# A change to a kernel

A Trainium2 kernel in raw Bass. Each change is traced through the code before it is run; then its result is given, and at the end why.

## The inputs

From the reference program:

~~~python
kernel_name = 'mk_prb_d1_jaxref_r4_76b4dd'
~~~

The reference program's inputs, by name, type and shape:

~~~text
L0_attn_x: float32 [4, 1024, 256]
L0_attn_Wb: float32 [256, 256]
L0_attn_init_A: float32 [256, 16]
L0_attn_init_B: float32 [16, 256]
L0_attn_ln_gamma: float32 [256]
L0_attn_ln_beta: float32 [256]
L0_attn_Wp: float32 [256, 256]
L0_ffn_router_w: float32 [32, 256]
L0_ffn_router_b: float32 [32]
L0_ffn_weights1: float32 [32, 256, 64]
L0_ffn_bias1: float32 [32, 64]
L0_ffn_weights2: float32 [32, 64, 256]
L0_ffn_bias2: float32 [32, 256]
~~~

## The kernel

This version passes the check below.

~~~python
from contextlib import ExitStack
import concourse.bass as bass
from concourse import mybir
from concourse.alu_op_type import AluOpType as ALU
F32 = mybir.dt.float32
BF16 = mybir.dt.bfloat16
I32 = mybir.dt.int32
ACT = mybir.ActivationFunctionType
AX = mybir.AxisListType
P = 128
D = 256
KH = D // P
N = 4096
TILES = N // P
BATCHES = 4
TB = TILES // BATCHES
TG = TB // 2
GT = TG * P
R = 16
CHUNK = 64
CB = TB * P // CHUNK
CG = CB // 2
E = 32
H = 64
ITEMS = 64
CREDIT = 1
CLEARED = 12
RING = 8
MADE = 6
BANKS = 4
EARLY_BASE = 3
QUEUE = 8
LR = 0.01 * 2.0
SCALING = 2.0
EPS = 1e-5
PK = 1 << 12
EARLY = [("ident", P), ("w64", KH * 64), ("rb", E), ("edesc", E), ("wp", KH * D), ("a", KH * R), ("gb", KH * 2)]
LATE = [("eiota", E), ("icol", 1), ("ones", P), ("ntri", P), ("sh", 6 * P), ("blk", P), ("diag", GT),
        ("wpt", KH * D), ("wbt", KH * D), ("atrep", D), ("btrep", KH * P)]
class Count:
    def __init__(self, at):
        self.at, self.k = at, 0
    def __call__(self, k=1):
        self.k += k
        return self.at + self.k
def build(nc, x, early, late, wx, out):
    ctx = ExitStack()
    with ctx:
        def sb(name, shape, dt=F32):
            return ctx.enter_context(nc.sbuf_tensor(name, shape, dt))
        def sem(name):
            return ctx.enter_context(nc.semaphore(name))
        def pair(name):
            return [sem(f"{name}{h}") for h in range(2)]
        xs_dram = nc.dram_tensor("xs_dram", [N, D], F32, kind="Internal").ap()
        y_dram = nc.dram_tensor("y_dram", [ITEMS * P, D], F32, kind="Internal").ap()
        e_sb = sb("e_sb", [P, sum(w for _, w in EARLY)])
        l_sb = sb("l_sb", [P, sum(w for _, w in LATE)])
        col = {}
        for t, names in ((e_sb, EARLY), (l_sb, LATE)):
            at = 0
            for n, w in names:
                col[n] = t[:, at:at + w]
                at += w
        ident, edesc, eiota, icol, ones, blk, diag = (col[k] for k in ("ident", "edesc", "eiota", "icol", "ones", "blk", "diag"))
        w64 = col["w64"].rearrange("p (k c) -> p k c", k=KH)
        wp = col["wp"].rearrange("p (k d) -> p k d", k=KH)
        a_w = col["a"].rearrange("p (k r) -> p k r", k=KH)
        gb = col["gb"].rearrange("p (k c) -> p k c", k=KH)
        wpt = col["wpt"].rearrange("p (k h) -> p k h", k=KH)
        wbt = col["wbt"].rearrange("p (k h) -> p k h", k=KH)
        btrep = col["btrep"].rearrange("p (k c) -> p k c", k=KH)
        shift = [col["sh"][:, i * P:(i + 1) * P] for i in range(6)]
        wpgt = sb("wpgt", [P, KH, D])
        gbn = sb("gbn", [P, KH, 2])
        ws = sb("ws", [2, D])
        bwa = sb("bwa", [P, KH, R])
        g1b1 = sb("g1b1", [P, 2, R])
        at2 = sb("at2", [P, D])
        ones_bf = sb("ones_bf", [P, P], BF16)
        ntri_bf = sb("ntri_bf", [P, P], BF16)
        reset2 = sb("reset2", [P, KH * 2 * R, CB])
        x_all = sb("x_all", [P, TILES, D])
        xn_all = sb("xn_all", [P, TILES, D])
        xt_all = sb("xt_all", [P, TILES // TG, KH, GT])
        aeff = sb("aeff", [P, 2, 2, D])
        beff = sb("beff", [P, 2, KH, P])
        xst = sb("xst", [P, KH, N + P])
        shared = xst[:].rearrange("p k n -> p (k n)")
        used = [0]
        def before_xst(shape):
            size = 1
            for w in shape[1:]:
                size *= w
            view = shared[0:shape[0], used[0]:used[0] + size]
            used[0] += size
            assert used[0] <= KH * (N + P)
            names = "abcd"[:len(shape) - 1]
            return view.rearrange(f"p ({' '.join(names)}) -> p {' '.join(names)}", **dict(zip(names, shape[1:])))
        e_raw = before_xst([P, TILES, R])
        e_all = sb("e_all", [P, BATCHES, TB + 1, R])
        p_all = sb("p_all", [P, BATCHES, TB + 1, R])
        nr = sb("nr", [P, 2, TILES])
        sums = sb("sums", [P, 2, TILES])
        ms = sb("ms", [P, TILES, 2])
        r2 = sb("r2", [P, 2, TILES])
        zero = sb("zero", [P, 512], BF16)
        stats = sb("stats", [P, TB, 6])
        mv = sb("mv", [P, TB, 2])
        nrm = sb("nrm", [P, 4, TB])
        lg = before_xst([P, 3, TB, E])
        oh_all = sb("oh_all", [P, E, TILES], BF16)
        best = sb("best", [P, 2, TB])
        cin = before_xst([P, E, TILES])
        place = before_xst([P, E, TILES])
        squares = shared[:, used[0] - 2 * E * TILES:used[0]].rearrange("p (t d) -> p t d", d=D)
        reset = before_xst([P, E, TILES])
        rt = before_xst([P, 10, E])
        qi = sb("qi", [P, E], I32)
        vi = sb("vi", [P, 4, TILES], I32)
        item = sb("item", [P, 4])
        item_row = sb("item_row", [1, 2 * P], I32)
        tmp2 = before_xst([P, 3, TILES])
        tmp_e = before_xst([P, TILES, R])
        qe = sb("qe", [P, TB, 3, 2 * R])
        macc = sb("macc", [P, KH, 2 * R, CB])
        acc = cin.rearrange("p (k a) (b c) -> p k (a b) c", k=KH, c=CB)
        sraw = sb("sraw", [2, R, CB])
        sacc = sb("sacc", [2, R, CB])
        accm = before_xst([P, KH, 2, P])
        sqb = before_xst([P, 2, KH, P])
        saccm = sb("saccm", [2, 2, P])
        sqa = before_xst([P, 2, D])
        cols = sb("cols", [P, 6, 2])
        dnb = before_xst([P, 2, P])
        midm = before_xst([P, 2, GT])
        WX = KH * H + 1 + D
        w_s = sb("w_s", [P, RING, WX])
        h_s = sb("h_s", [H + 1, RING, P])
        y_s = xn_all[:, 0:RING, :]
        SLOTS, ROOMS = 4, 6
        xs_s = xn_all[:, 0:ROOMS * TG, :].rearrange("p (s t) d -> p s t d", s=ROOMS)
        ps = ctx.enter_context(nc.psum_tensor("ps", [P, 8, 512], F32))
        x_in = [sem(f"x_in{g}") for g in range(TILES // TG)]
        early_in, late_in = sem("early_in"), sem("late_in")
        dv = sem("dv")
        pad_ok, wa_ps, w64_ok, made_ok, g1_ps, g1_ok = (sem(n) for n in ("pad_ok", "wa_ps", "w64_ok", "made_ok", "g1_ps", "g1_ok"))
        var_ok, dev_ok, nr_ok, lg_ps, lg_read, ep_ok, oh_ok = (sem(n) for n in ("var_ok", "dev_ok", "nr_ok", "lg_ps", "lg_read", "ep_ok", "oh_ok"))
        xn_ok, tr_ps, xt_ok = pair("xn_ok"), pair("tr_ps"), pair("xt_ok")
        base_ps, base_added, counted = sem("base_ps"), sem("base_added"), sem("counted")
        rank_ps, item_ok, item_ps, place_ok, row_ok = (sem(n) for n in ("rank_ps", "item_ok", "item_ps", "place_ok", "row_ok"))
        scattered = sem("scattered")
        sq_ok, v2_ok, sd2_ok, eb_ok = sem("sq_ok"), sem("v2_ok"), sem("sd2_ok"), sem("eb_ok")
        sh_ps, q_ok, e_ok, acc_ps, macc_ok, acc_ok, accm_ok = (sem(n) for n in ("sh_ps", "q_ok", "e_ok", "acc_ps", "macc_ok", "acc_ok", "accm_ok"))
        at_ps, sqa_ok, sqb_ok, cb_ps, cb_ok, nsq_ps, nsq_ok = (sem(n) for n in ("at_ps", "sqa_ok", "sqb_ok", "cb_ps", "cb_ok", "nsq_ps", "nsq_ok"))
        tn_ok, nb_ps, beff_ok, aeff_ok, mid_ps, mid_ok = (sem(n) for n in ("tn_ok", "nb_ps", "beff_ok", "aeff_ok", "mid_ps", "mid_ok"))
        o_ps, o_read = pair("o_ps"), pair("o_read")
        xs_in = [sem(f"xs_in{g}") for g in range(TILES // TG)]
        xst_ps, xst_a, xst_v = sem("xst_ps"), sem("xst_a"), sem("xst_v")
        w_in, h_ps, h_ok, y_ps, y_ok = ([sem(f"{n}{s}") for s in range(RING)] for n in ("w_in", "h_ps", "h_ok", "y_ps", "y_ok"))
        y_out = pair("y_out")
        added = [sem(f"added{s}") for s in range(QUEUE)]
        stored = sem("stored")
        tr = [ps[:, 2 * s:2 * s + 2, :] for s in range(SLOTS)]
        lgp = [ps[:, 4 + i, :].rearrange("p (t c) -> p t c", t=TB) for i in range(2)]
        wa = ps[:, 6, 0:KH * R].rearrange("p (k r) -> p k r", k=KH)
        g1p = ps[:, 7, 0:2 * R].rearrange("p (k r) -> p k r", k=2)
        wsp = ps[0:2, 7, 256:512]
        rank = ps[:, 4:6, :].rearrange("p b n -> p (b n)")
        total = ps[:, 6:8, :].rearrange("p b n -> p (b n)")
        rowp = ps[0:1, 4, 0:256]
        shp = [ps[:, h, 0:TG * 96].rearrange("p (t g c) -> p t g c", t=TG, g=3) for h in range(2)]
        sp_ = ps[0:2, 0, :]
        accp = ps[:, 2:4, :]
        atp = [ps[:, 0, 0:D], ps[:, 1, 0:D]]
        cbp, nsqp = ps[:, 1, 256:258], ps[:, 1, 258:260]
        nbp = [ps[:, 2 + h, 384:512] for h in range(2)]
        midp = [ps[:, 2, :], ps[:, 3, :]]
        midp = [midp, [ps[:, 6, :], ps[:, 7, :]]]
        pairp = [ps[:, 4 + q, :].rearrange("p (t d) -> p t d", t=2) for q in range(4)]
        def bank_of(pair):
            return pair % 4 if pair < TB else pair % 2
        op = [ps[:, 4 + t // 2, (t % 2) * D:(t % 2 + 1) * D] for t in range(TB)]
        hp = [ps[0:H, s % BANKS, 0:P] for s in range(RING)]
        yp = [ps[:, BANKS + s % BANKS, 0:D] for s in range(RING)]
        x_v = x.rearrange("(t p) d -> p t d", p=P)
        out_v = out.rearrange("(t p) d -> p t d", p=P)
        xs_v = xs_dram.rearrange("(t p) d -> p t d", p=P)
        y_v = y_dram.rearrange("(i p) d -> p i d", p=P)
        ROUNDS = ITEMS // RING
        HALF = RING // 2
        def group(b, h):
            return bass.ds(b * TB + h * TG, TG)
        GATHER_ORDER = [*range(2 * TB, TILES), *range(0, 2 * TB)]
        def gathered(t):
            at = GATHER_ORDER.index(t)
            return added[at % QUEUE], 16 * (at // QUEUE + 1)
        block = ctx.enter_context(nc.Block())
        @block.sync
        def _(sync):
            for free in (*y_ps, *y_ok):
                sync.sem_inc(free, CREDIT)
            for g in range(TILES // TG):
                sync.dma_start(x_all[:, g * TG:(g + 1) * TG, :], x_v[:, g * TG:(g + 1) * TG, :]).then_inc(x_in[g], 16)
                if g == 4:
                    sync.dma_start(l_sb[:], late).then_inc(late_in, 16)
            def experts_of(i):
                _, values = nc.values_load_multi_w_load_instructions(
                    item_row[0:1, bass.ds(i * RING, RING)], engines=[mybir.EngineType.SP], min_val=0, max_val=E - 1,
                    skip_runtime_bounds_check_because="the routing's minimum with E - 1 bounds them")
                return values
            def load_weights(i, s, expert):
                sync.wait_ge(y_ps[s], CREDIT + i)
                sync.dma_start(w_s[:, s], wx[bass.ds(expert, 1)].rearrange("e p c -> p (e c)")).then_inc(w_in[s], 16)
            def store_half(i, q):
                for s in range(q * HALF, (q + 1) * HALF):
                    sync.wait_ge(y_ok[s], CREDIT + i + 1)
                sync.dma_start(y_v[:, bass.ds(i * RING + q * HALF, HALF), :], y_s[:, q * HALF:(q + 1) * HALF, :]).then_inc(y_out[q], 16)
            sync.wait_ge(row_ok, 1)
            experts = experts_of(0)
            for s in range(RING):
                load_weights(0, s, experts[s])
            sync.wait_ge(scattered, 16 * TILES)
            sync.wait_ge(acc_ps, 2)
            for g in range(TILES // TG):
                if g == 4:
                    sync.wait_ge(acc_ps, 3)
                if g >= ROOMS:
                    sync.wait_ge(xst_ps, g - ROOMS + 1)
                sync.dma_start(xs_s[:, g % ROOMS], xs_v[:, g * TG:(g + 1) * TG, :]).then_inc(xs_in[g], 16)
            with sync.Fori(1, ROUNDS) as i:
                experts = experts_of(i)
                for q in range(2):
                    for s in range(q * HALF, (q + 1) * HALF):
                        load_weights(i, s, experts[s])
                    store_half(i - 1, q)
            for q in range(2):
                store_half(ROUNDS - 1, q)
            for g in (4, 5, 0, 1, 2, 3, 6, 7):
                if g < 4:
                    for t in range(g * TG, (g + 1) * TG):
                        sync.wait_ge(*gathered(t))
                else:
                    sync.wait_ge(o_read[g % 2], g // 2 + 1)
                sync.dma_start(out_v[:, g * TG:(g + 1) * TG, :], x_all[:, g * TG:(g + 1) * TG, :]).then_inc(stored, 16)
            sync.wait_ge(stored, 16 * (TILES // TG))
        @block.gpsimd
        def _(pool):
            clear = [(h_s[H:H + 1], 1.0),
                     (zero[:], 0.0), (p_all[:, :, 0], 0.0), (e_all[:, :, TB], 0.0), (qe[:, :, 0, R:], 0.0),
                     (macc[:, :, :, 0:1], 0.0), (sraw[:, :, 0:1], 0.0), (reset2[:], 1.0),
                     (reset2[:, :, 0:1], 0.0), (reset[:], 1.0), (reset[:, :, 0:1], 0.0), (ones_bf[:], 1.0)]
            for i, (what, value) in enumerate(clear):
                nc.gpsimd.memset(what, value).then_inc(pad_ok, 1)
                pool.wait_ge(pad_ok, i + 1)
            pool.wait_ge(early_in, 16)
            pool.wait_ge(late_in, 16)
            made = [nc.gpsimd.tensor_scalar(wpgt[:, k], wpt[:, k], gb[:, k, 0:1], None, ALU.mult) for k in range(KH)]
            made += [nc.gpsimd.tensor_scalar(gbn[:, :, 0], gb[:, :, 0], -1.0, None, ALU.mult),
                     nc.gpsimd.tensor_copy(gbn[:, :, 1], gb[:, :, 1]),
                     nc.gpsimd.tensor_scalar(at2[:], col["atrep"], SCALING, None, ALU.mult),
                     nc.gpsimd.tensor_copy(ntri_bf[:], col["ntri"])]
            for m in made:
                m.then_inc(made_ok, 1)
            pool.wait_ge(place_ok, 1)
            for t in range(TILES):
                pool.indirect_dma_start(xs_dram, bass.IndirectOffsetOnAxis(vi[:, 1, t:t + 1], axis=0),
                                        xn_all[:, t, :], None).then_inc(scattered, 16)
            pool.wait_ge(beff_ok, 6)
            for h in range(2):
                pool.wait_ge(o_ps[h], 2)
            nc.gpsimd.memset(xst[:, :, N:], 0.0).then_inc(pad_ok, 1)
            for q in range(2):
                pool.wait_ge(y_out[q], CREDIT + 16 * ROUNDS)
            for h in range(2):
                pool.wait_ge(o_read[h], 2)
            for at, t in enumerate(GATHER_ORDER):
                if at >= QUEUE:
                    pool.wait_ge(added[at % QUEUE], 16 * (at // QUEUE))
                pool.indirect_dma_start(x_all[:, t, :], None, y_dram, bass.IndirectOffsetOnAxis(vi[:, 3, t:t + 1], axis=0),
                                        compute_op=ALU.add).then_inc(added[at % QUEUE], 16)
        @block.scalar
        def _(act):
            act.dma_start(e_sb[:], early).then_inc(early_in, 16)
            def deviation(b):
                act.wait_ge(var_ok, b + 1)
                nc.scalar.activation(nrm[:, 1], nrm[:, 0], ACT.Sqrt).then_inc(dev_ok, 1)
            def keep_logits(b):
                act.wait_ge(lg_read, b + 1)
                nc.scalar.activation(e_raw[:, b * TB:(b + 1) * TB], lgp[b % 2][:, :, E:E + R], ACT.Copy)
                nc.scalar.activation(p_all[:, b, 1:], lgp[b % 2][:, :, E + R:], ACT.Copy).then_inc(ep_ok, 1)
            def keep_transposes(b, h):
                act.wait_ge(tr_ps[h], b + 1)
                nc.scalar.activation(xt_all[:, 2 * b + h, 1], tr[h][:, 1], ACT.Copy).then_inc(xt_ok[h], 1)
            def sum_squares(b, tiles):
                for t in tiles:
                    last = nc.scalar.activation(squares[:, t], xn_all[:, b * TB + t], ACT.Square, accum_out=sums[:, 1, b * TB + t:b * TB + t + 1])
                return last
            def second_deviation(b0, b1):
                act.wait_ge(v2_ok, 1 if b0 == 0 else 2)
                nc.scalar.activation(ms[:, b0 * TB:b1 * TB, 1], tmp2[:, 2, b0 * TB:b1 * TB], ACT.Sqrt).then_inc(sd2_ok, 1)
            deviation(0)
            for b in range(BATCHES):
                act.wait_ge(nr_ok, b + 1)
                for h in range(2):
                    for t in range(b * TB + h * TG, b * TB + (h + 1) * TG):
                        last = nc.scalar.activation(xn_all[:, t], x_all[:, t], ACT.Identity, bias=nr[:, 1, t:t + 1],
                                                    scale=nr[:, 0, t:t + 1], accum_out=sums[:, 0, t:t + 1])
                    last.then_inc(xn_ok[h], 1)
                    if h == (b == 0) and b + 1 < BATCHES:
                        deviation(b + 1)
                keep_transposes(b, 0)
                if b:
                    act.wait_ge(sq_ok, b)
                sum_squares(b, range(0, TG))
                keep_transposes(b, 1)
                if b == 1:
                    act.wait_ge(pad_ok, CLEARED)
                if b:
                    keep_logits(b - 1)
                if b == 2:
                    act.wait_ge(g1_ps, 1)
                    nc.scalar.activation(g1b1[:], g1p, ACT.Copy)
                    nc.scalar.activation(ws[:], wsp, ACT.Copy).then_inc(g1_ok, 1)
                act.wait_ge(xn_ok[1], b + 1)
                sum_squares(b, range(TG, TB)).then_inc(sq_ok, 1)
                if b == 2:
                    second_deviation(0, 2)
            keep_logits(BATCHES - 1)
            def updates(b):
                for h in range(2):
                    act.wait_ge(q_ok, 2 * b + h + 1)
                    nc.scalar.activation(qe[:, h * TG:(h + 1) * TG, 1:3, R:], shp[h][:, :, 1:3, R:], ACT.Copy).then_inc(e_ok, 1)
                if b == 1:
                    second_deviation(2, BATCHES)
                act.wait_ge(acc_ps, b + 1)
                if b:
                    act.wait_ge(acc_ok, b)
                for k in range(KH):
                    nc.scalar.activation(macc[:, k, :, 1:], accp[:, k, 0:(CB - 1) * 2 * R].rearrange("p (c r) -> p r c", r=2 * R), ACT.Copy)
                nc.scalar.activation(sraw[:, :, 1:], sp_[:, 0:(CB - 1) * 2 * R].rearrange("p (c r) -> p r c", r=2 * R)[:, 0:R, :],
                                     ACT.Copy).then_inc(macc_ok, 1)
                act.wait_ge(acc_ok, b + 1)
                for k in range(KH):
                    nc.scalar.activation(accm[:, k].rearrange("p h (r c) -> p h r c", c=CG),
                                         acc[:, k, 0:R, :].rearrange("p r (h c) -> p h r c", c=CG), ACT.Copy)
                nc.scalar.activation(saccm[:].rearrange("p h (r c) -> p h r c", c=CG),
                                     sacc[:].rearrange("p r (h c) -> p h r c", c=CG), ACT.Copy).then_inc(accm_ok, 1)
                for h in range(2):
                    act.wait_ge(at_ps, 2 * b + h + 1)
                    if b:
                        act.wait_ge(cb_ok, b)
                    nc.scalar.activation(sqa[:, h], atp[h], ACT.Square, accum_out=cols[:, 0, h:h + 1]).then_inc(sqa_ok, 1)
                act.wait_ge(nsq_ok, b + 1)
                nc.scalar.activation(cols[:, 3], cols[:, 2], ACT.Sqrt, scale=LR * LR).then_inc(tn_ok, 1)
            for b in range(3):
                updates(b)
            for g in range(TILES // TG):
                act.wait_ge(xst_ps, g + 1)
                nc.scalar.activation(xst[:, 1, g * GT:(g + 1) * GT], tr[g % SLOTS][:, 1], ACT.Copy).then_inc(xst_a, 1)
            with act.Fori(0, ROUNDS) as i:
                for s in range(RING):
                    act.wait_ge(h_ps[s], i + 1)
                    nc.scalar.activation(h_s[0:H, s], hp[s], ACT.Relu, bias=w_s[0:H, s, KH * H:KH * H + 1]).then_inc(h_ok[s], 1)
            updates(3)
        @block.vector
        def _(dve):
            for free in y_out:
                dve.sem_inc(free, CREDIT)
            vec = nc.vector
            n = Count(0)
            def mine(instruction):
                instruction.then_inc(dv, 1)
                dve.wait_ge(dv, n())
            def norm(b):
                for t in range(TB):
                    if t % TG == 0:
                        dve.wait_ge(x_in[2 * b + t // TG], 16)
                    last = vec.bn_stats(stats[:, t], x_all[:, b * TB + t])
                mine(last)
                for t in range(TB):
                    last = vec.bn_aggr(mv[:, t], stats[:, t])
                mine(last)
                vec.tensor_scalar(nrm[:, 0], mv[:, :, 1], EPS, None, ALU.add).then_inc(var_ok, 1)
                dve.wait_ge(dev_ok, b + 1)
                mine(vec.reciprocal(nrm[:, 2], nrm[:, 1]))
                mine(vec.tensor_tensor(nrm[:, 3], nrm[:, 2], nrm[:, 2], ALU.mult))
                mine(vec.tensor_tensor(nrm[:, 3], nrm[:, 3], nrm[:, 0], ALU.mult))
                mine(vec.tensor_scalar(nrm[:, 3], nrm[:, 3], -0.5, 1.5, ALU.mult, ALU.add))
                now = slice(b * TB, (b + 1) * TB)
                mine(vec.tensor_tensor(nr[:, 0, now], nrm[:, 2], nrm[:, 3], ALU.mult))
                vec.scalar_tensor_tensor(nr[:, 1, now], mv[:, :, 0], -1.0, nr[:, 0, now], ALU.mult, ALU.mult).then_inc(nr_ok, 1)
            def choose(b):
                dve.wait_ge(lg_ps, b + 1)
                wide = lambda row: row.unsqueeze(1).broadcast_to([P, TB, E])
                deep = lambda number: number.unsqueeze(2).broadcast_to([P, TB, E])
                vec.tensor_tensor(lg[:, 0], lgp[b % 2][:, :, 0:E], wide(col["rb"]), ALU.add).then_inc(lg_read, 1)
                dve.wait_ge(lg_read, b + 1)
                mine(vec.tensor_reduce(best[:, 0], lg[:, 0], AX.X, ALU.max))
                mine(vec.tensor_tensor(lg[:, 1], lg[:, 0], deep(best[:, 0]), ALU.is_ge))
                mine(vec.tensor_tensor(lg[:, 2], lg[:, 1], wide(edesc), ALU.mult))
                mine(vec.tensor_reduce(best[:, 1], lg[:, 2], AX.X, ALU.max))
                vec.tensor_tensor(oh_all[:, :, b * TB:(b + 1) * TB].rearrange("p e t -> p t e"), lg[:, 2], deep(best[:, 1]),
                                  ALU.is_equal).then_inc(oh_ok, 1)
            def errors(b0, b1):
                tiles, last_one = slice(b0 * TB, b1 * TB), b1 == BATCHES
                wide = lambda v: v[:, tiles].unsqueeze(2).broadcast_to([P, (b1 - b0) * TB, R])
                mean, raw, work, dev = ms[:, tiles, 0], e_raw[:, tiles], tmp_e[:, tiles], ms[:, tiles, 1]
                dve.wait_ge(sq_ok, b1)
                vec.tensor_scalar(mean, sums[:, 0, tiles], 1.0 / D, None, ALU.mult).then_inc(dv, 1)
                vec.tensor_scalar(tmp2[:, 0, tiles], sums[:, 1, tiles], 1.0 / D, EPS, ALU.mult, ALU.add).then_inc(dv, 1)
                dve.wait_ge(dv, n(2))
                mine(vec.tensor_tensor(tmp2[:, 1, tiles], mean, mean, ALU.mult))
                vec.tensor_tensor(tmp2[:, 2, tiles], tmp2[:, 0, tiles], tmp2[:, 1, tiles], ALU.subtract).then_inc(v2_ok, 1)
                dve.wait_ge(sd2_ok, 1 + last_one)
                mine(vec.reciprocal(r2[:, 0, tiles], dev))
                mine(vec.scalar_tensor_tensor(r2[:, 1, tiles], mean, -1.0, r2[:, 0, tiles], ALU.mult, ALU.mult))
                dve.wait_ge(g1_ok, 1)
                dve.wait_ge(ep_ok, b1)
                vec.tensor_tensor(raw, raw, wide(r2[:, 0]), ALU.mult).then_inc(dv, 1)
                vec.tensor_tensor(work, wide(r2[:, 1]), g1b1[:, 0].unsqueeze(1).broadcast_to([P, (b1 - b0) * TB, R]), ALU.mult).then_inc(dv, 1)
                dve.wait_ge(dv, n(2))
                mine(vec.tensor_tensor(work, raw, work, ALU.add))
                vec.tensor_tensor(e_all[:, b0:b1, 0:TB], work.rearrange("p (b t) r -> p b t r", t=TB),
                                  g1b1[:, 1].unsqueeze(1).unsqueeze(1).broadcast_to([P, b1 - b0, TB, R]), ALU.add).then_inc(eb_ok, 1)
            norm(0)
            dve.wait_ge(early_in, 16)
            dve.wait_ge(wa_ps, 1)
            for k in range(KH):
                vec.tensor_scalar(w64[:, k, E:E + R], wa[:, k], gb[:, k, 0:1], None, ALU.mult)
                last = vec.tensor_scalar(bwa[:, k], wa[:, k], gb[:, k, 1:2], None, ALU.mult)
            last.then_inc(w64_ok, 1)
            for b in range(BATCHES):
                if b + 1 < BATCHES:
                    norm(b + 1)
                for h in range(2):
                    dve.wait_ge(tr_ps[h], b + 1)
                    vec.tensor_copy(xt_all[:, 2 * b + h, 0], tr[h][:, 0]).then_inc(xt_ok[h], 1)
                if b:
                    choose(b - 1)
                if b == 2:
                    errors(0, 2)
            choose(BATCHES - 1)
            carry = reset2[:].rearrange("p a c -> p (a c)")
            def apart(b):
                for h in range(2):
                    dve.wait_ge(sh_ps, 2 * b + h + 1)
                    for g in range(3):
                        t = b * TB + h * TG
                        last = vec.tensor_tensor(qe[:, h * TG:(h + 1) * TG, g, 0:R], shp[h][:, :, g, 0:R],
                                                 r2[:, 0, t:t + TG].unsqueeze(2).broadcast_to([P, TG, R]), ALU.mult)
                    last.then_inc(q_ok, 1)
            def sum_chunks(b):
                dve.wait_ge(macc_ok, b + 1)
                vec.tensor_tensor_scan(acc.rearrange("p k r c -> p (k r c)"), carry,
                                       macc[:].rearrange("p k r c -> p (k r c)"), 0.0, ALU.mult, ALU.add)
                vec.tensor_tensor_scan(sacc[:].rearrange("p r c -> p (r c)"), carry[0:2, 0:R * CB],
                                       sraw[:].rearrange("p r c -> p (r c)"), 0.0, ALU.mult, ALU.add).then_inc(acc_ok, 1)
                dve.wait_ge(acc_ok, b + 1)
                for h in range(2):
                    for k in range(KH):
                        v = acc[:, k, R:, h * CG:(h + 1) * CG]
                        last = vec.tensor_tensor(sqb[:, h, k].rearrange("p (r c) -> p r c", c=CG), v, v, ALU.mult)
                last.then_inc(sqb_ok, 1)
            def add_base(pairs):
                for q in pairs:
                    dve.wait_ge(base_ps, q + 1)
                    xo = x_all[:, 2 * q:2 * q + 2, :]
                    vec.tensor_tensor(xo, pairp[bank_of(q)], xo, ALU.add).then_inc(base_added, 1)
            def mask(b, h):
                dve.wait_ge(mid_ps, 2 * b + h + 1)
                vec.tensor_tensor(midm[:, h], midp[b < EARLY_BASE][h], diag, ALU.mult).then_inc(mid_ok, 1)
            def add_up(b, h):
                if b >= 2:
                    for t in range(b * TB + h * TG, b * TB + (h + 1) * TG):
                        dve.wait_ge(*gathered(t))
                dve.wait_ge(o_ps[h], b + 1)
                for q in range(TG // 2):
                    t = h * TG + 2 * q
                    xo = x_all[:, b * TB + t:b * TB + t + 2, :]
                    last = vec.tensor_tensor(xo, ps[:, 4 + t // 2, :].rearrange("p (t d) -> p t d", t=2), xo, ALU.add)
                last.then_inc(o_read[h], 1)
            def norms(b):
                dve.wait_ge(cb_ps, b + 1)
                dve.wait_ge(sqa_ok, 2 * b + 2)
                vec.tensor_tensor(cols[:, 1], cbp, cols[:, 0], ALU.add).then_inc(cb_ok, 1)
                dve.wait_ge(nsq_ps, b + 1)
                vec.tensor_scalar(cols[:, 2], nsqp, 1e-30, None, ALU.max).then_inc(nsq_ok, 1)
                dve.wait_ge(tn_ok, b + 1)
                mine(vec.tensor_scalar(cols[:, 4], cols[:, 3], 1e-6, None, ALU.add))
                mine(vec.reciprocal(cols[:, 5], cols[:, 4]))
                mine(vec.tensor_scalar(cols[:, 4], cols[:, 5], 1.0, -LR, ALU.min, ALU.mult))
                mine(vec.tensor_scalar(cols[:, 5], cols[:, 4], SCALING, None, ALU.mult))
                for h in range(2):
                    vec.tensor_scalar(dnb[:, h], ident, cols[:, 4, h:h + 1], None, ALU.mult)
                for h in range(2):
                    last = vec.scalar_tensor_tensor(aeff[:, b % 2, h], atp[h], cols[:, 5, h:h + 1], at2[:], ALU.mult, ALU.add)
                last.then_inc(aeff_ok, 1)
            def clipped_b(b):
                for h in range(2):
                    dve.wait_ge(nb_ps, 2 * b + h + 1)
                    for k in range(KH):
                        vec.tensor_tensor(beff[:, h, k].rearrange("p (r c) -> p r c", c=CG), acc[:, k, R:, h * CG:(h + 1) * CG],
                                          nbp[h].rearrange("p (r c) -> p r c", c=CG), ALU.mult).then_inc(dv, 1)
                    dve.wait_ge(dv, n(2))
                    vec.tensor_tensor(beff[:, h], beff[:, h], btrep, ALU.add).then_inc(beff_ok, 1)
            def step(b):
                apart(b)
                mask(b - 1, 0)
                if b == 1:
                    errors(2, BATCHES)
                if b < EARLY_BASE:
                    add_base((TB + 2 * b - 2,))
                sum_chunks(b)
                mask(b - 1, 1)
                if b < EARLY_BASE:
                    add_base((TB + 2 * b - 1,))
                norms(b)
                add_up(b - 1, 0)
                clipped_b(b)
                add_up(b - 1, 1)
            apart(0)
            flat = lambda t: t.rearrange("p e t -> p (e t)")
            dve.wait_ge(rank_ps, 1)
            mine(vec.tensor_tensor_scan(flat(cin[:]), flat(reset[:]), total, 0.0, ALU.mult, ALU.add))
            vec.tensor_tensor(flat(place[:]), rank, flat(cin[:]), ALU.add).then_inc(counted, 1)
            dve.wait_ge(counted, 1)
            tiles, cn, ct, off, dist, pack, cmp, sel, found = (rt[:, i] for i in range(9))
            num = cin[:, :, TILES - 1]
            mine(vec.tensor_scalar(qi[:], num, float(P - 1), None, ALU.add))
            mine(vec.tensor_scalar(qi[:], qi[:], 7, 7, ALU.arith_shift_right, ALU.logical_shift_left))
            mine(vec.tensor_copy(tiles, qi[:]))
            always = col["ones"][:, 0:E]
            vec.tensor_tensor_scan(cn, always, num, 0.0, ALU.mult, ALU.add).then_inc(dv, 1)
            vec.tensor_tensor_scan(ct, always, tiles, 0.0, ALU.mult, ALU.add).then_inc(dv, 1)
            dve.wait_ge(dv, n(2))
            mine(vec.tensor_tensor(off, cn, num, ALU.subtract))
            mine(vec.tensor_tensor(dist, ct, tiles, ALU.subtract))
            mine(vec.tensor_tensor(dist, dist, off, ALU.subtract))
            mine(vec.scalar_tensor_tensor(pack, dist, float(PK), off, ALU.mult, ALU.add))
            mine(vec.tensor_tensor(place[:], place[:], pack.unsqueeze(2).broadcast_to([P, E, TILES]), ALU.add))
            mine(vec.tensor_tensor(place[:], place[:], oh_all[:], ALU.mult))
            mine(vec.tensor_reduce(found, place[:].rearrange("p e t -> p t e"), AX.X, ALU.add))
            mine(vec.tensor_copy(vi[:, 0], found))
            vec.tensor_scalar(vi[:, 1], vi[:, 0], PK - 1, None, ALU.bitwise_and).then_inc(place_ok, 1)
            vec.tensor_scalar(vi[:, 2], vi[:, 0], 12, None, ALU.arith_shift_right).then_inc(dv, 1)
            dve.wait_ge(dv, n())
            dve.wait_ge(place_ok, 1)
            vec.tensor_tensor(vi[:, 3], vi[:, 1], vi[:, 2], ALU.add)
            sum_chunks(0)
            add_base(range(0, 4))
            norms(0)
            add_base(range(4, 6))
            clipped_b(0)
            mine(vec.tensor_scalar(cmp, ct, icol, None, ALU.is_le))
            mine(vec.tensor_reduce(item[:, 2:3], cmp, AX.X, ALU.add))
            mine(vec.tensor_scalar(item[:, 0:1], item[:, 2:3], float(E - 1), None, ALU.min))
            mine(vec.scalar_tensor_tensor(sel, eiota, item[:, 0:1], dist, ALU.is_equal, ALU.mult))
            mine(vec.tensor_reduce(item[:, 3:4], sel, AX.X, ALU.add))
            mine(vec.tensor_tensor(item[:, 2:3], icol, item[:, 3:4], ALU.subtract))
            vec.tensor_scalar(item[:, 1:2], item[:, 2:3], float(N), None, ALU.min).then_inc(item_ok, 1)
            add_base(range(6, 8))
            dve.wait_ge(item_ps, 1)
            vec.tensor_copy(item_row[:], rowp).then_inc(row_ok, 1)
            step(1)
            step(2)
            for g in range(TILES // TG):
                dve.wait_ge(xst_ps, g + 1)
                vec.tensor_copy(xst[:, 0, g * GT:(g + 1) * GT], tr[g % SLOTS][:, 0]).then_inc(xst_v, 1)
            with dve.Fori(0, ROUNDS) as i:
                for s in range(RING):
                    dve.wait_ge(y_ps[s], CREDIT + i + 1)
                    if s % HALF == 0:
                        dve.wait_ge(y_out[s // HALF], CREDIT + 16 * i)
                    vec.tensor_scalar(y_s[:, s], yp[s], 0.0, None, ALU.max).then_inc(y_ok[s], 1)
            step(3)
            mask(3, 0)
            add_up(3, 0)
            mask(3, 1)
            add_up(3, 1)
        @block.tensor
        def _(pe):
            mm = nc.tensor.matmul
            pe.wait_ge(early_in, 16)
            for m in range(KH):
                for k in range(KH):
                    last = mm(wa[:, m], wp[:, k, m * P:(m + 1) * P], a_w[:, k], start=(k == 0), stop=(k == KH - 1))
            last.then_inc(wa_ps, 1)
            def transpose_group(s, rows, done):
                for t in range(TG):
                    for k in range(KH):
                        last = nc.tensor.transpose(tr[s][:, k, t * P:(t + 1) * P], rows[:, t, k * P:(k + 1) * P], ident)
                last.then_inc(done, 1)
            def shifts(b):
                pe.wait_ge(eb_ok, 1 + b // 2)
                if b:
                    pe.wait_ge(aeff_ok, b)
                for h in range(2):
                    t0, t1 = h * TG, (h + 1) * TG
                    p_b, e_b = p_all[:, b], e_all[:, b]
                    mm(shp[h][:, :, 0, 0:R], shift[0], p_b[:, t0:t1], start=True, stop=False)
                    mm(shp[h][:, :, 1, 0:R], shift[1], p_b[:, t0 + 1:t1 + 1], start=False, stop=False)
                    mm(shp[h][:, :, 2, 0:R], shift[2], p_b[:, t0 + 1:t1 + 1], start=False, stop=False)
                    mm(shp[h][:, :, 1, R:], shift[3], e_b[:, t0:t1], start=False, stop=False)
                    mm(shp[h][:, :, 2, R:], shift[4], e_b[:, t0:t1], start=False, stop=False)
                    mm(shp[h][:, :, 2, R:], shift[5], e_b[:, t0 + 1:t1 + 1], start=False, stop=True).then_inc(sh_ps, 1)
            for b in range(BATCHES):
                for h in range(2):
                    pe.wait_ge(xn_ok[h], b + 1)
                    if b:
                        pe.wait_ge(xt_ok[h], 2 * b)
                    transpose_group(h, xn_all[:, b * TB + h * TG:b * TB + (h + 1) * TG], tr_ps[h])
                pe.wait_ge(w64_ok, 1)
                if b > 1:
                    pe.wait_ge(ep_ok, b - 1)
                if b == 2:
                    pe.wait_ge(made_ok, MADE)
                    for k in range(KH):
                        mm(g1p[:, 0], ones, w64[:, k, E:E + R], start=(k == 0), stop=(k == KH - 1))
                    for k in range(KH):
                        mm(g1p[:, 1], ones, bwa[:, k], start=(k == 0), stop=(k == KH - 1))
                    for k in range(KH):
                        last = mm(wsp, gbn[:, k], wpt[:, k], start=(k == 0), stop=(k == KH - 1))
                    last.then_inc(g1_ps, 1)
                for h in range(2):
                    pe.wait_ge(xt_ok[h], 2 * b + 2)
                    for t in range(TG):
                        for k in range(KH):
                            last = mm(lgp[b % 2][:, h * TG + t], xt_all[:, 2 * b + h, k, t * P:(t + 1) * P], w64[:, k], start=(k == 0), stop=(k == KH - 1))
                last.then_inc(lg_ps, 1)
            pe.wait_ge(pad_ok, CLEARED)
            shifts(0)
            pe.wait_ge(oh_ok, BATCHES)
            pe.wait_ge(ep_ok, BATCHES)
            pe.wait_ge(g1_ok, 1)
            oh = oh_all[:].rearrange("p e t -> p (e t)")
            for c in range(2):
                mm(total[:, c * 512:(c + 1) * 512], ones_bf[:], oh[:, c * 512:(c + 1) * 512], start=True, stop=True)
            for c in range(2):
                last = mm(rank[:, c * 512:(c + 1) * 512], ntri_bf[:], oh[:, c * 512:(c + 1) * 512], start=True, stop=True)
            last.then_inc(rank_ps, 1)
            def sums_of_chunks(b):
                if b:
                    pe.wait_ge(beff_ok, 2 * b)
                for k in range(KH):
                    mm(accp[:, k], zero[:, 0:P], zero[:, 0:512], start=True, stop=False)
                pe.wait_ge(q_ok, 2 * b + 2)
                pe.wait_ge(e_ok, 2 * b + 2)
                mm(sp_, zero[:, 0:2], zero[:, 0:512], start=True, stop=False)
                for t in range(TB):
                    g = 1 if t == 0 else 0
                    rhs = qe[:, t, g:]
                    cols_ = slice((2 * t - 1 + g) * 2 * R, (2 * t + 2) * 2 * R)
                    for k in range(KH):
                        mm(accp[:, k, cols_], xn_all[:, b * TB + t, k * P:(k + 1) * P], rhs, start=False, stop=(t == TB - 1))
                    last = mm(sp_[:, cols_], ms[:, b * TB + t], rhs, start=False, stop=(t == TB - 1))
                last.then_inc(acc_ps, 1)
            def updates_of_a(b):
                pe.wait_ge(accm_ok, b + 1)
                for h in range(2):
                    for k in range(KH):
                        mm(atp[h], accm[:, k, h], wpgt[:, k], start=(k == 0), stop=False)
                    mm(atp[h], saccm[:, h], ws[:], start=False, stop=True).then_inc(at_ps, 1)
            def squares_of_b(b):
                pe.wait_ge(sqb_ok, b + 1)
                pe.wait_ge(sqa_ok, 2 * b + 2)
                for h in range(2):
                    for k in range(KH):
                        last = mm(cbp[:, h:h + 1], sqb[:, h, k], ones[:, 0:1], start=(k == 0), stop=(k == KH - 1))
                last.then_inc(cb_ps, 1)
            def base(b, tiles):
                for t in tiles:
                    h = t // TG
                    if t % TG == 0:
                        pe.wait_ge(o_read[h], b)
                    for k in range(KH):
                        mm(op[t], xt_all[:, 2 * b + h, k, (t % TG) * P:(t % TG + 1) * P], wbt[:, k], start=(k == 0 and t % 2 == 0), stop=False)
            def early_base(pairs):
                for q in pairs:
                    if q == 0:
                        pe.wait_ge(counted, 1)
                    if q == TB:
                        pe.wait_ge(base_added, TB)
                        pe.wait_ge(row_ok, 1)
                    elif q == TB + 2:
                        pe.wait_ge(o_read[0], 1)
                    elif 4 <= q < TB:
                        pe.wait_ge(base_added, q - 3)
                    for t in range(2 * q, 2 * q + 2):
                        for k in range(KH):
                            last = mm(pairp[bank_of(q)][:, t % 2], xt_all[:, t // TG, k, (t % TG) * P:(t % TG + 1) * P], wbt[:, k],
                                      start=(k == 0), stop=(k == KH - 1))
                    last.then_inc(base_ps, 1)
            def mid(b, halves=range(2)):
                for h in halves:
                    if h == 0 and b == 0:
                        pe.wait_ge(base_added, TB)
                    if h == 0 and 0 < b < EARLY_BASE:
                        pe.wait_ge(o_read[1], b)
                    pe.wait_ge(beff_ok, 2 * b + h + 1)
                    for k in range(KH):
                        last = mm(midp[b < EARLY_BASE][h], beff[:, h, k], xt_all[:, 2 * b + h, k], start=(k == 0), stop=(k == KH - 1))
                    last.then_inc(mid_ps, 1)
            def lora(b, tiles):
                for t in tiles:
                    h = t // TG
                    if t % TG == 0:
                        pe.wait_ge(mid_ok, 2 * b + h + 1)
                        if h == 0 and b < EARLY_BASE - 1:
                            pe.wait_ge(base_added, TB + 2 * b + 2)
                        if 0 < b < EARLY_BASE:
                            pe.wait_ge(o_read[h], b)
                    last = mm(op[t], midm[:, h, (t % TG) * P:(t % TG + 1) * P], aeff[:, b % 2, h],
                              start=(b < EARLY_BASE and t % 2 == 0), stop=(t % 2 == 1))
                    if t % TG == TG - 1:
                        last.then_inc(o_ps[h], 1)
            def common_factor(b):
                pe.wait_ge(cb_ok, b + 1)
                mm(nsqp, blk, cols[:, 1], start=True, stop=True).then_inc(nsq_ps, 1)
            def factors_of_b(b):
                pe.wait_ge(aeff_ok, b + 1)
                for h in range(2):
                    mm(nbp[h], ones, dnb[:, h], start=True, stop=True).then_inc(nb_ps, 1)
            sums_of_chunks(0)
            early_base(range(0, 4))
            updates_of_a(0)
            early_base(range(4, 5))
            squares_of_b(0)
            common_factor(0)
            early_base(range(5, 7))
            factors_of_b(0)
            early_base(range(7, 8))
            pe.wait_ge(item_ok, 1)
            pe.wait_ge(base_added, 5)
            for c in range(2):
                last = nc.tensor.transpose(rowp[:, c * P:(c + 1) * P], item[:, c:c + 1], ident)
            last.then_inc(item_ps, 1)
            def step(b):
                shifts(b)
                if b < EARLY_BASE:
                    early_base((TB + 2 * b - 2,))
                mid(b - 1, range(0, 1))
                sums_of_chunks(b)
                mid(b - 1, range(1, 2))
                if b < EARLY_BASE:
                    early_base((TB + 2 * b - 1,))
                lora(b - 1, range(0, 4))
                updates_of_a(b)
                squares_of_b(b)
                lora(b - 1, range(4, 6))
                common_factor(b)
                lora(b - 1, range(6, 8))
                factors_of_b(b)
            step(1)
            step(2)
            left_by = [(aeff_ok, 3), (beff_ok, 6), (o_read[0], 2), (o_read[1], 2)]
            for g in range(TILES // TG):
                if g < SLOTS:
                    pe.wait_ge(*left_by[g])
                else:
                    pe.wait_ge(xst_a, g - SLOTS + 1)
                    pe.wait_ge(xst_v, g - SLOTS + 1)
                pe.wait_ge(xs_in[g], 16)
                transpose_group(g % SLOTS, xs_s[:, g % ROOMS], xst_ps)
            pe.wait_ge(xst_a, TILES // TG)
            pe.wait_ge(xst_v, TILES // TG)
            pe.wait_ge(pad_ok, CLEARED + 1)
            def first_tokens(i, s, count):
                _, values = nc.values_load_multi_w_load_instructions(
                    item_row[0:1, bass.ds(P + i * RING + s, count)], engines=[mybir.EngineType.PE], min_val=0, max_val=N,
                    skip_runtime_bounds_check_because="the routing's minimum with N bounds them")
                return values
            def first_layer(i, s, first_token):
                pe.wait_ge(w_in[s], 16 * (i + 1))
                for k in range(KH):
                    last = mm(hp[s], w_s[:, s, k * H:(k + 1) * H], xst[:, k, bass.ds(first_token, P)], start=(k == 0), stop=(k == KH - 1))
                last.then_inc(h_ps[s], 1)
            def second_layer(i, s):
                pe.wait_ge(h_ok[s], i + 1)
                if s % 2 == 0:
                    if s < BANKS:
                        pe.wait_ge(y_ok[s + 1 + BANKS], CREDIT + i)
                    else:
                        pe.wait_ge(y_ok[s + 1 - BANKS], CREDIT + i + 1)
                mm(yp[s], h_s[:, s], w_s[0:H + 1, s, KH * H + 1:], start=True, stop=True).then_inc(y_ps[s], 1)
            AHEAD = 2
            tokens = first_tokens(0, 0, AHEAD)
            for s in range(AHEAD):
                first_layer(0, s, tokens[s])
            def one_round(i, last):
                tokens = first_tokens(i, AHEAD, RING - AHEAD if last else RING)
                for s in range(RING):
                    ahead = s + AHEAD
                    if ahead < RING:
                        first_layer(i, ahead, tokens[s])
                    elif not last:
                        first_layer(i + 1, ahead - RING, tokens[s])
                    second_layer(i, s)
            with pe.Fori(0, ROUNDS - 1) as i:
                one_round(i, False)
            one_round(ROUNDS - 1, True)
            for s in range(BANKS, RING):
                pe.wait_ge(y_ok[s], CREDIT + ROUNDS)
            step(3)
            base(3, range(0, 4))
            mid(3, range(0, 1))
            base(3, range(4, 8))
            lora(3, range(0, 4))
            mid(3, range(1, 2))
            lora(3, range(4, 8))
def kernel(L0_attn_x, L0_attn_Wb, L0_attn_init_A, L0_attn_init_B, L0_attn_ln_gamma, L0_attn_ln_beta, L0_attn_Wp,
           L0_ffn_router_w, L0_ffn_router_b, L0_ffn_weights1, L0_ffn_bias1, L0_ffn_weights2, L0_ffn_bias2):
    import numpy as np
    import concourse.bacc as bacc
    from concourse.bass_utils import run_bass_kernel_spmd
    f = lambda a: np.ascontiguousarray(np.asarray(a))
    halves = lambda a: f(a).reshape(KH, P, -1).transpose(1, 0, 2).reshape(P, -1)
    eye = np.eye(P, dtype=np.float32)
    k, m = np.arange(P)[:, None], np.arange(P)[None, :]
    shifts = [(k == P - 1) & (m == 0), (k == m - 1) & (m <= CHUNK), (k == m - 1) & (m > CHUNK),
              (k == m + 1) & (m < CHUNK), (k == m + 1) & (m >= CHUNK), (k == 0) & (m == P - 1)]
    router, b_t = f(L0_ffn_router_w).T, f(L0_attn_init_B).T
    parts = {
        "ident": eye,
        "w64": halves(np.concatenate([router, np.zeros((D, R), np.float32), b_t], 1)),
        "rb": np.tile(f(L0_ffn_router_b), (P, 1)),
        "edesc": np.tile(E - np.arange(E), (P, 1)),
        "wp": halves(L0_attn_Wp),
        "a": halves(L0_attn_init_A),
        "gb": halves(np.stack([f(L0_attn_ln_gamma), f(L0_attn_ln_beta)], 1)),
        "eiota": np.tile(np.arange(E), (P, 1)),
        "icol": P * np.arange(P)[:, None],
        "ones": np.ones((P, P)),
        "ntri": -1.0 * (k >= m),
        "sh": np.concatenate(shifts, 1),
        "blk": k % CG == m % CG,
        "diag": k % CG == np.arange(GT)[None, :] // CHUNK,
        "wpt": halves(f(L0_attn_Wp).T),
        "wbt": halves(f(L0_attn_Wb).T),
        "atrep": np.repeat(f(L0_attn_init_A).T, CG, 0),
        "btrep": halves(np.repeat(b_t, CG, 1)),
    }
    pack = lambda names: np.concatenate([parts[n].astype(np.float32) for n, _ in names], 1)
    w1 = f(L0_ffn_weights1).reshape(E, KH, P, H).transpose(0, 2, 1, 3).reshape(E, P, KH * H)
    below = lambda parts: np.concatenate([*parts, np.zeros((E, P - sum(p.shape[1] for p in parts), parts[0].shape[2]), np.float32)], 1)
    b1 = below([f(L0_ffn_bias1)[:, :, None]])
    w2 = below([f(L0_ffn_weights2), f(L0_ffn_bias2)[:, None, :]])
    arrays = {"x": f(L0_attn_x).reshape(N, D), "early": pack(EARLY), "late": pack(LATE), "wx": np.concatenate([w1, b1, w2], 2)}
    nc = bacc.Bacc("TRN2", target_bir_lowering=False, num_devices=1)
    args = [nc.dram_tensor(n, list(a.shape), F32, kind="ExternalInput").ap() for n, a in arrays.items()]
    out = nc.dram_tensor("out", [N, D], F32, kind="ExternalOutput").ap()
    build(nc, *args, out)
    got = run_bass_kernel_spmd(nc, [{n: np.ascontiguousarray(a) for n, a in arrays.items()}], core_ids=[0])
    return got.results[0]["out"].reshape(L0_attn_x.shape)
~~~

## The check

Each version is built for the chip and then run in the instruction-level simulator with its race detector on. The run must end, and the outputs must be finite and agree with the reference within bounds. A version can fail by a data race, a semaphore race, a deadlock, NaN or inf, wrong values, a read of memory that it has not written, or a refusal by the build. The simulator fills memory that was never written with NaN and refuses most reads of bytes that still belong to an earlier tile.

## Change 1, to the kernel above

~~~diff
--- before.py
+++ after.py
@@ -168,7 +168,7 @@
         wsp = ps[0:2, 7, 256:512]
         rank = ps[:, 4:6, :].rearrange("p b n -> p (b n)")
         total = ps[:, 6:8, :].rearrange("p b n -> p (b n)")
-        rowp = ps[0:1, 4, 0:256]
+        rowp = ps[0:1, 5, 0:256]
         shp = [ps[:, h, 0:TG * 96].rearrange("p (t g c) -> p t g c", t=TG, g=3) for h in range(2)]
         sp_ = ps[0:2, 0, :]
         accp = ps[:, 2:4, :]
@@ -506,15 +506,13 @@
                     vec.tensor_tensor(beff[:, h], beff[:, h], btrep, ALU.add).then_inc(beff_ok, 1)
             def step(b):
                 apart(b)
-                mask(b - 1, 0)
+                if b < EARLY_BASE:
+                    add_base((TB + b - 1,))
                 if b == 1:
                     errors(2, BATCHES)
-                if b < EARLY_BASE:
-                    add_base((TB + 2 * b - 2,))
                 sum_chunks(b)
+                mask(b - 1, 0)
                 mask(b - 1, 1)
-                if b < EARLY_BASE:
-                    add_base((TB + 2 * b - 1,))
                 norms(b)
                 add_up(b - 1, 0)
                 clipped_b(b)
@@ -564,6 +562,7 @@
             vec.tensor_copy(item_row[:], rowp).then_inc(row_ok, 1)
             step(1)
             step(2)
+            add_base(range(10, 12))
             for g in range(TILES // TG):
                 dve.wait_ge(xst_ps, g + 1)
                 vec.tensor_copy(xst[:, 0, g * GT:(g + 1) * GT], tr[g % SLOTS][:, 0]).then_inc(xst_v, 1)
@@ -679,12 +678,9 @@
                 for q in pairs:
                     if q == 0:
                         pe.wait_ge(counted, 1)
-                    if q == TB:
-                        pe.wait_ge(base_added, TB)
-                        pe.wait_ge(row_ok, 1)
-                    elif q == TB + 2:
-                        pe.wait_ge(o_read[0], 1)
-                    elif 4 <= q < TB:
+                    if q > TB:
+                        pe.wait_ge(o_read[0], (q - TB + 1) // 2)
+                    elif q >= 4:
                         pe.wait_ge(base_added, q - 3)
                     for t in range(2 * q, 2 * q + 2):
                         for k in range(KH):
@@ -706,8 +702,10 @@
                     h = t // TG
                     if t % TG == 0:
                         pe.wait_ge(mid_ok, 2 * b + h + 1)
+                        if h == 0 and b == 0:
+                            pe.wait_ge(row_ok, 1)
                         if h == 0 and b < EARLY_BASE - 1:
-                            pe.wait_ge(base_added, TB + 2 * b + 2)
+                            pe.wait_ge(base_added, TB + b + 1)
                         if 0 < b < EARLY_BASE:
                             pe.wait_ge(o_read[h], b)
                     last = mm(op[t], midm[:, h, (t % TG) * P:(t % TG + 1) * P], aeff[:, b % 2, h],
@@ -729,31 +727,28 @@
             common_factor(0)
             early_base(range(5, 7))
             factors_of_b(0)
-            early_base(range(7, 8))
+            early_base(range(7, 9))
             pe.wait_ge(item_ok, 1)
-            pe.wait_ge(base_added, 5)
+            pe.wait_ge(base_added, 6)
             for c in range(2):
                 last = nc.tensor.transpose(rowp[:, c * P:(c + 1) * P], item[:, c:c + 1], ident)
             last.then_inc(item_ps, 1)
             def step(b):
                 shifts(b)
-                if b < EARLY_BASE:
-                    early_base((TB + 2 * b - 2,))
-                mid(b - 1, range(0, 1))
                 sums_of_chunks(b)
-                mid(b - 1, range(1, 2))
-                if b < EARLY_BASE:
-                    early_base((TB + 2 * b - 1,))
-                lora(b - 1, range(0, 4))
+                mid(b - 1)
                 updates_of_a(b)
+                lora(b - 1, range(0, 2))
                 squares_of_b(b)
-                lora(b - 1, range(4, 6))
+                lora(b - 1, range(2, 4))
                 common_factor(b)
-                lora(b - 1, range(6, 8))
+                lora(b - 1, range(4, 8))
                 factors_of_b(b)
             step(1)
+            early_base(range(9, 10))
             step(2)
-            left_by = [(aeff_ok, 3), (beff_ok, 6), (o_read[0], 2), (o_read[1], 2)]
+            early_base(range(10, 12))
+            left_by = [(aeff_ok, 3), (beff_ok, 6), (base_added, 12), (o_read[1], 2)]
             for g in range(TILES // TG):
                 if g < SLOTS:
                     pe.wait_ge(*left_by[g])
~~~

### Trace

1. Diff, in order.
 - `rowp` moves from PSUM bank 4 to bank 5.
 - DVE `step`: `add_base` takes one pair, `TB + b - 1`, right after `apart`. `mask(b - 1, 0)` moves behind `sum_chunks`. The second `add_base` goes.
 - DVE gains `add_base(range(10, 12))` after `step(2)`.
 - `early_base`: pairs above 8 wait on `o_read[0]` at `(q - TB + 1) // 2`; pairs 4 to 8 wait on `base_added` at `q - 3`. The old `row_ok` and `base_added` TB waits for q == 8 go.
 - `lora`: gains `row_ok` for b = 0; its `base_added` threshold becomes `TB + b + 1`.
 - PE prologue: pairs 7 and 8 together; wait `base_added` 6 before the `rowp` transposes.
 - PE `step`: both `mid` halves follow `sums_of_chunks`, and `lora` is split 0-2, 2-4, 4-8.
 - PE: pair 9 after `step(1)`, pairs 10 and 11 after `step(2)`; `left_by[2]` becomes `(base_added, 12)`.

2. Bank map. `bank_of` gives pairs 0 to 7 banks 4,5,6,7,4,5,6,7, and pairs 8 to 11 banks 4,5,4,5. `op[t]` lies in bank `4 + t // 2`, so tiles 0-3 use banks 4 and 5, and tiles 4-7 banks 6 and 7. `midp[True]` is banks 6 and 7.

3. Is `rowp` safe in bank 5? Its previous user is pair 5. `pe.wait_ge(base_added, 6)` means pairs 0 to 5 have been added. The next write of bank 5 is `lora(0)` at t = 2, behind the `row_ok` wait taken at t = 0. Closed by those two waits.

4. Is pair 8 safe in bank 4? q = 8 waits `base_added` 5, so pair 4 has been read. DVE does `add_base(range(4, 6))` before `clipped_b(0)`, and those pairs are issued by `early_base(range(4, 5))` and `early_base(range(5, 7))`, so nothing blocks. DVE adds pair 8 in `step(1)`, where `base_ps` 9 is already due. `lora(0)` t = 0 waits `base_added` 9 before reusing bank 4. Ordered.

5. Does `step(1)` deadlock with the new order? PE: shifts, sums, `mid(0)`, updates, lora. DVE: `apart(1)`, pair 8, `errors`, `sum_chunks(1)`, both masks, `norms(1)`. `sum_chunks(1)` needs `macc_ok` 2, from ACT after `acc_ps` 2, which PE posts before `mid(0)`. `mid(0)` needs `base_added` 8 and `beff_ok` 1 and 2, all earlier. `updates_of_a(1)` needs `accm_ok` 2, which follows `acc_ok` 2 from `sum_chunks`. The lora parts need `mid_ok` 1 and 2; both masks come before `norms`. `common_factor(1)` needs `cb_ok` 2 from `norms(1)`, which needs `cb_ps` 2 from `squares_of_b(1)`, already issued. No cycle.

6. Mid banks in `step(1)`: `lora(0)` t = 4 waits `mid_ok` 2, so both masks have finished with banks 6 and 7. `midm` is rewritten only after `mid(1)`, which follows `lora(0)` on PE, and MATMULs complete in program order by the Trainium skill's page on TensorE. Fine.

7. Pair 9 after `step(1)`: threshold (9 - 8 + 1) // 2 = 1. `o_read[0]` 1 is posted by `add_up(0, 0)`, after banks 4 and 5 were read. Bank 5 is free. DVE adds pair 9 in `step(2)`, and `lora(1)` waits `base_added` 8 + 1 + 1 = 10. Correct.

8. Pair 10 after `step(2)`: threshold (10 - 8 + 1) // 2 = 3 // 2 = 1. Its bank is 4. What last wrote bank 4? In `step(2)`, `lora(1, range(0, 2))` put tiles 0 and 1 of batch 1 there. Their reader is `add_up(1, 0)`, whose first instruction reads `ps[:, 4 + t // 2, :]` with t = 0, bank 4, and whose last posts `o_read[0]` 2. The wait at 1 was met back in `step(1)`, so it holds nothing. Does anything else order the read before the write?

9. Among PE's last waits before pair 10: `mid(1)` takes `o_read[1]` 1; `lora(1)` takes `mid_ok` 3 and 4, `base_added` 10, `o_read[h]` 1; `common_factor(2)` takes `cb_ok` 3; `factors_of_b(2)` takes `aeff_ok` 3. DVE posts `aeff_ok` 3 at the end of `norms(2)`, and `step` runs `norms(b)` and then `add_up(b - 1, 0)`. So the latest thing PE has seen precedes the read. After that wait PE issues two `nbp` matmuls and then writes pair 10 with `start=(k == 0)` into bank 4, while DVE reads that bank. Nothing orders the two.

10. Consequence: the Trainium skill's PSUM page says a TensorE write and a VectorE read of one bank and quadrant at once raise a collision, and must be semaphore-guarded. If the write lands first, `add_up(1, 0)` also adds pair 10's base to tiles 8 and 9 in place of the LoRA term. Either way it is a pair of unordered accesses to bank 4.

11. Pair 11: threshold 4 // 2 = 2, bank 5, covered by `add_up(1, 0)` in full. That wait comes after pair 10's matmuls, so it does not help bank 4.

12. Remaining places. DVE reaches `add_base(range(10, 12))` after `clipped_b(2)` (its `nb_ps` comes from `factors_of_b(2)`) and `add_up(1, 1)`; pair 11 needs only `o_read[0]` 2, so no deadlock. `left_by[2]` at 12 covers banks 4 and 5, since pairs 10 and 11 come after `add_up(1, 0)` on DVE.

13. The gather adds into `x_all` tiles 20 to 23, now touched later by `add_base`. Pool waits `y_out` at `CREDIT + 16 * ROUNDS`; those stores follow `y_ok`, which follows DVE work behind `y_ps`, which PE posts only after `base_added` 12. Ordered.

14. Weighing: the one fault is pair 10 overwriting bank 4 without a wait on the second `o_read[0]`. Nothing on the page orders it, so a race detector should report it whatever the timing; wrong values would be secondary. The forecast is a data race on PSUM bank 4 between the pair 10 matmul and `add_up(1, 0)`.

Verdict before the run: it fails with a data race (chance of passing: 4 in 100).

### Result

The version failed with a data race.

~~~text
PsumBankConflict: PSUM bank conflict (core 0): PE WRITE(ps) and the earlier DVE READ(ps) both use PSUM bank 4, partitions 0-31, and nothing orders them: the earlier instruction is DVE instruction #271 and engine PE is only synchronized with DVE instructions through #270.
Prior Instruction I-1255 : DVE TensorTensor wait:S[o_ps0]>=2 out=[dt.float32@x_all_set+2048:[[8192, 128], [1, 512]]] in=[dt.float32@ps_set+2048:[[4096, 128], [1, 512]], dt.float32@x_all_set+2048:[[8192, 128], [1, 512]]] op=AluOpType.add 
Current Instruction I-1854 :  PE Matmult wait:S[o_read0]>=1 out=[dt.float32@ps_set+2048:[[4096, 128], [1, 256]]] in=[dt.float32@l_sb_set+2209:[[3233, 128], [1, 256]], dt.float32@xt_all_set+5120:[[8192, 128], [1, 128]]] start_tensor_calc=True stop_tensor_calc=False tile_size=(128, 128) tile_position=(0, 0) 
~~~

## Trying a fix

Steps 8 and 9 found this. I-1854, waiting `o_read0` >= 1, is pair 10's first matmul into bank 4; DVE #271, waiting `o_ps0` >= 2, is the first read in `add_up(1, 0)`. Pair 10 needs threshold 2, with pairs 9 and 11 keeping 1 and 2.

~~~diff
--- before.py
+++ after.py
@@ -680,5 +680,5 @@
                         pe.wait_ge(counted, 1)
                     if q > TB:
-                        pe.wait_ge(o_read[0], (q - TB + 1) // 2)
+                        pe.wait_ge(o_read[0], (q - TB + 2) // 2)
                     elif q >= 4:
                         pe.wait_ge(base_added, q - 3)
~~~

The formula now gives 1, 2, 2 for pairs 9, 10, 11, so pair 10 starts after both reads of `add_up(1, 0)`. No deadlock follows: `lora(1)` has already posted `o_ps[0]` 2, and DVE runs that `add_up` before `clipped_b(2)`. The remaining risk is a second fault in the moved masks or in `rowp`, but their bank waits trace cleanly and the base counts reach 12. Chance of passing: 94 in 100.

The patched version passed the check.

The run confirms, for the simulator, that threshold 2 for pair 10 closes the race and that neither a deadlock nor a second fault follows; the patched version was not run on a chip. The patch cures the fault. It gives up only the overlap of pair 10's matmuls with `add_up(1, 0)`. A separate `pe.wait_ge(o_read[0], 2)` before `early_base(range(10, 12))` would do the same.

## Why change 1 failed

A wait protects a reused bank only if reaching its count implies that the bank's latest reader before the new write has finished: the reader posts the count, or something ordered after the reader does. Threshold 1 is the count that `add_up(0, 0)` posts.

The first passing kernel issued pair 10 inside `step(2)`, before `lora(1)`, where that reader was still the latest.

A chip would be exposed too: the PSUM page says a TensorE write and a VectorE read of one bank and quadrant at once raise `PSUM_COLLISION`, unarbitrated. Not run on a chip.

The trace in hindsight. The forecast was right, by the right cause. Steps 8 and 9 decided it, and both hold. Recounted: `base_added` 9 for `lora(0)`, 10 for `lora(1)`, and threshold 2 for pair 11 all hold. The pass of the patched version bears out, for the simulator, the order argued in steps 3 to 7 and 11 to 13, including the absence of a deadlock and of a second race on bank 5 or on `x_all`.

To carry over. When a matmul into a reused PSUM bank moves to a later point in the program, recompute each wait threshold against the bank's latest reader at the new place; a count already met earlier on that engine adds no order at the new place.
